# Host-transposed copy of x loaded by DMA in place of the on-chip transposes and PSUM copies that fed the projection

A Trainium2 kernel in raw Bass, reviewed for correctness before it was run.

## The reference

~~~python
import numpy as np
import jax
import jax.numpy as jnp
def _softmax(x, axis=-1):
    return jax.nn.softmax(x, axis=axis)
def _gelu(x):
    return jax.nn.gelu(x, approximate=True)
def _silu(x):
    return jax.nn.silu(x)
def _sigmoid(x):
    return jax.nn.sigmoid(x)
def _layernorm(x, axis=-1, eps=1e-05):
    m = jnp.mean(x, axis=axis, keepdims=True)
    v = jnp.var(x, axis=axis, keepdims=True)
    return (x - m) / jnp.sqrt(v + eps)
def _scatter_add(tgt, idx, src, axis=0):
    return tgt.at[idx].add(src)
def _segment_sum(src, seg, n):
    return jax.ops.segment_sum(src, seg, n)
kernel_name = 'mk_cond_resid_d2_seqx_r4_1a945f'
def setup_inputs(seed: int=0):
    np.random.seed(seed)
    _w = jnp.asarray
    def _rec_inputs():
        import jax
        import jax.numpy as jnp
        _rk = jax.random.key(seed)
        x = -7.109e-05 + 0.9999 * jax.random.normal(jax.random.fold_in(_rk, 1), (32, 256, 256), jnp.float32)
        _lenS = 256 - jax.random.randint(jax.random.fold_in(_rk, 7), (32,), 0, max(1, 256 // 4) + 1, jnp.int32)
        _lenS2 = 256 - jax.random.randint(jax.random.fold_in(_rk, 8), (32,), 0, max(1, 256 // 4) + 1, jnp.int32)
        itok_B_0_3 = jax.random.randint(jax.random.fold_in(_rk, 11), (32,), 0, 4, jnp.int32)
        itok_B_0_2 = jax.random.randint(jax.random.fold_in(_rk, 12), (32,), 0, 3, jnp.int32)
        return (x, itok_B_0_3, itok_B_0_2)
    x, itok_B_0_3, itok_B_0_2 = _rec_inputs()
    def _L0_cond_setup():
        import jax, jax.numpy as jnp
        import numpy as np
        D = 256
        RANK = 16
        ALPHA = 16.0
        SCALING = ALPHA / RANK
        N_LANG = 4
        B, S = (32, 512)
        key = jax.random.key(seed)
        k1, k2, k3, k4, k5 = jax.random.split(key, 5)
        x = jax.random.normal(k1, (B, S, D), dtype=jnp.float32)
        language_ids = jax.random.randint(k2, (B,), 0, N_LANG, dtype=jnp.int32)
        lora_A = jax.random.normal(k3, (N_LANG, RANK, D), dtype=jnp.float32) * 0.02
        lora_B = jax.random.normal(k4, (N_LANG, D, RANK), dtype=jnp.float32) * 0.02
        lang_embed = jax.random.normal(k5, (N_LANG, D), dtype=jnp.float32) * 0.02
        return {'x': x, 'language_ids': language_ids, 'lora_A': lora_A, 'lora_B': lora_B, 'lang_embed': lang_embed}
    _L0_cond_all = _L0_cond_setup()
    _L0_cond_in = {k: v for k, v in _L0_cond_all.items() if k in ('lora_A', 'lora_B', 'lang_embed')}
    del _L0_cond_all
    def _L1_cond_setup():
        import jax, jax.numpy as jnp
        import numpy as np
        NEG_INF = -1e+30
        key = jax.random.key(seed)
        k1, k2, k3, k4, k5 = jax.random.split(key, 5)
        B, S, D, A = (16, 256, 256, 64)
        hidden = jax.random.normal(k1, (B, S, D), dtype=jnp.float32)
        W1 = jax.random.normal(k2, (D, A), dtype=jnp.float32) / np.sqrt(D)
        b1 = jax.random.normal(k3, (A,), dtype=jnp.float32) * 0.01
        v = jax.random.normal(k4, (A,), dtype=jnp.float32) / np.sqrt(A)
        prompt_type_ids = jax.random.randint(k5, (B,), 0, 3, dtype=jnp.int32)
        return {'hidden': hidden, 'W1': W1, 'b1': b1, 'v': v, 'prompt_type_ids': prompt_type_ids}
    _L1_cond_all = _L1_cond_setup()
    _L1_cond_in = {k: v for k, v in _L1_cond_all.items() if k in ('W1', 'b1', 'v')}
    del _L1_cond_all
    return {'x': x, 'itok_B_0_3': itok_B_0_3, 'itok_B_0_2': itok_B_0_2, 'L0_cond_lora_A': _L0_cond_in['lora_A'], 'L0_cond_lora_B': _L0_cond_in['lora_B'], 'L0_cond_lang_embed': _L0_cond_in['lang_embed'], 'L1_cond_W1': _L1_cond_in['W1'], 'L1_cond_b1': _L1_cond_in['b1'], 'L1_cond_v': _L1_cond_in['v']}
def reference(x, itok_B_0_3, itok_B_0_2, L0_cond_lora_A, L0_cond_lora_B, L0_cond_lang_embed, L1_cond_W1, L1_cond_b1, L1_cond_v):
    import jax
    import jax.numpy as jnp
    def _L0_cond_ref(x, language_ids, lora_A, lora_B, lang_embed):
        import jax, jax.numpy as jnp
        import numpy as np
        D = 256
        RANK = 16
        ALPHA = 16.0
        SCALING = ALPHA / RANK
        N_LANG = 4
        B, S = (32, 512)
        A = lora_A[language_ids]
        Bm = lora_B[language_ids]
        emb = lang_embed[language_ids]
        t = jnp.einsum('bsd,brd->bsr', x, A)
        lora_out = jnp.einsum('bsr,bdr->bsd', t, Bm) * SCALING
        return lora_out + emb[:, None, :]
    def _L1_cond_ref(hidden, W1, b1, v, prompt_type_ids):
        import jax, jax.numpy as jnp
        import numpy as np
        NEG_INF = -1e+30
        B, S, D = hidden.shape
        attn_in = jnp.tanh(jnp.einsum('bsd,da->bsa', hidden, W1) + b1)
        scores = jnp.einsum('bsa,a->bs', attn_in, v)
        idx = jnp.arange(S)
        j = idx[:, None]
        l = idx[None, :]
        prefix_m = l <= j
        postfix_m = l >= j
        cloze_m = l != j
        pt = prompt_type_ids[:, None, None]
        mask = jnp.where(pt == 0, prefix_m[None], jnp.where(pt == 1, postfix_m[None], cloze_m[None]))
        masked_scores = jnp.where(mask, scores[:, None, :], NEG_INF)
        p = jax.nn.softmax(masked_scores, axis=-1)
        cnt = jnp.sum(mask, axis=-1).astype(hidden.dtype)
        pooled = jnp.einsum('bjl,bld->bjd', p, hidden) / cnt[..., None]
        return pooled
    x = x + _L0_cond_ref(x, itok_B_0_3, L0_cond_lora_A, L0_cond_lora_B, L0_cond_lang_embed)
    x = x + _L1_cond_ref(x, L1_cond_W1, L1_cond_b1, L1_cond_v, itok_B_0_2)
    return x
_drawn_inputs = setup_inputs
def setup_inputs(seed=0):
    import zlib
    import numpy as np
    out = dict(_drawn_inputs(seed))
    spreads = {}
    factors = {'L0_cond_lang_embed': 2.87, 'L1_cond_W1': 4.349, 'L1_cond_b1': 8.0, 'L1_cond_v': 4.502}
    for name, (base, spread) in spreads.items():
        noise = np.random.default_rng([zlib.crc32(name.encode()), seed]).standard_normal(out[name].shape)
        drawn = base * np.exp(spread * noise) if base else spread * noise
        out[name] = jnp.asarray(drawn.astype(out[name].dtype))
    for name, factor in factors.items():
        out[name] = (out[name] * factor).astype(out[name].dtype)
    return out
~~~

## The kernel before

This version passed the check below.

~~~python
import concourse.bass as bass
from concourse import mybir
from contextlib import ExitStack
def lora_prompt_pool_kernel(
    nc: bass.Bass,
    x: bass.AP,
    prompt_type: bass.AP,
    language: bass.AP,
    lora_A: bass.AP,
    lora_B: bass.AP,
    lang_embed: bass.AP,
    W1: bass.AP,
    b1: bass.AP,
    v: bass.AP,
    out: bass.AP,
):
    fp32 = mybir.dt.float32
    bf16 = mybir.dt.bfloat16
    f32r = mybir.dt.float32r
    i32 = mybir.dt.int32
    ALU = mybir.AluOpType
    ACT = mybir.ActivationFunctionType
    B, S, D = x.shape
    L, R, _ = lora_A.shape
    A = W1.shape[1]
    P = 128
    NS = S // P
    ND = D // P
    NT = 3
    U = 8
    V = 4
    T0 = A
    REP = 3
    TL = T0 + (REP - 1) * R
    M = T0 + REP * R
    K = M + 2
    DZ = D + 2
    NEG = -1e30
    BIG = 1e38
    LOG2E = 1.4426950408889634
    ROUND = 12582912.0
    LN2_HI = 0.693359375
    LN2_LO = -2.12194440e-4
    LN2 = 0.6931471805599453
    NUDGE = 6e-5
    x_v = x.rearrange("b (c p) d -> b p c d", p=P)
    out_v = out.rearrange("b (c p) d -> b p c d", p=P)
    ctx = ExitStack()
    with ctx:
        def sb(name, shape, dt=fp32):
            return ctx.enter_context(nc.sbuf_tensor(name, shape, dt))
        def sem(name):
            return ctx.enter_context(nc.semaphore(name))
        x_in = sb("x_in", [P, U, NS, D])
        x1 = sb("x1", [P, B, NS, DZ])
        xT = sb("xT", [P, 2, ND, S])
        tanh = sb("tanh", [2 * A, V, S])
        tT = sb("tT", [P, V, S], f32r)
        q = sb("q", [P, V, NS, S], f32r)
        yh = sb("yh", [P, V, NS, DZ], f32r)
        yl = sb("yl", [P, V, NS, DZ], f32r)
        o = sb("o", [P, V, NS, D])
        wall = sb("wall", [P, L, ND, M])
        wallB = sb("wallB", [P, L, D])
        wsel = sb("wsel", [P, V, ND, M])
        wselB = sb("wselB", [P, V, D], f32r)
        mask = sb("mask", [P, NT, NS, S], bf16)
        pick = sb("pick", [P, B, P], bf16)
        picked = sb("picked", [P, B])
        ident = sb("ident", [P, P])
        identb = sb("identb", [P, P], bf16)
        ones = sb("ones", [P, P])
        spare = sb("spare", [P, 1])
        lAn = sb("lAn", [L * R, D])
        lB = sb("lB", [P, L * ND, R])
        lBx = sb("lBx", [P, L * ND, P])
        hB = sb("hB", [P, L * D], f32r)
        rB = sb("rB", [P, L * D])
        w1 = sb("w1", [P, ND, A])
        own = sb("own", [L * R, L])
        G = sb("G", [L * R, L, A])
        b1r = sb("b1r", [1, A])
        v_sb = sb("v_sb", [2 * A, 1])
        v_hot = sb("v_hot", [2 * A, B // 2, B])
        v_row = sb("v_row", [2 * A, V, P])
        emb = sb("emb", [L, D])
        embT = sb("embT", [P, ND * L])
        biasL = sb("biasL", [L, A])
        bias = sb("bias", [A, B])
        ids_i = sb("ids_i", [P, 2, B], i32)
        ids = sb("ids", [P, 2, B])
        lang_hot = sb("lang_hot", [L, B])
        part = sb("part", [P, 1])
        low = sb("low", [P, 1])
        sign = sb("sign", [P, 1])
        cnt_t = sb("cnt_t", [P, NT, NS])
        cnt = sb("cnt", [P, B, NS])
        hot = sb("hot", [P, NT, B])
        type_i = sb("type_i", [B, 1], i32)
        type_r = sb("type_r", [B, 1])
        hot_r = sb("hot_r", [B, NT])
        cap = sb("cap", [B, NT])
        s_row = sb("s_row", [B, S])
        s_col = sb("s_col", [P, NS, B])
        n_col = sb("n_col", [P, NS, B])
        f_col = sb("f_col", [P, NS, B])
        g_col = sb("g_col", [P, NS, B])
        q_bias = sb("q_bias", [P, NS, B])
        n_row = sb("n_row", [B, S])
        pre = sb("pre", [B, S + 1])
        suf = sb("suf", [B, S + 1])
        m = sb("m", [B, 2, S])
        parts = sb("parts", [P, S], bf16)
        zc = sb("zc", [P, 2, NS])
        rz = sb("rz", [P, 2, NS])
        psum = ctx.enter_context(nc.psum_tensor("psum", [P, 8, 512], fp32))
        bank = [psum[:, i, :] for i in range(8)]
        xT_ps = [bank[0], bank[1]]
        proj_ps = [bank[2], bank[3]]
        lora_ps = [bank[4], bank[5]]
        score_ps = bank[6]
        work_ps = bank[7]
        arg_ps = [bank[0], bank[1]]
        pool_ps = [psum[:, 2:4, :], psum[:, 6:8, :]]
        core_loaded = sem("core_loaded")
        v_loaded = sem("v_loaded")
        more_loaded = sem("more_loaded")
        ident_ready = sem("ident_ready")
        consts = sem("consts")
        pick_ready = sem("pick_ready")
        mask_ready = sem("mask_ready")
        link_d = sem("link_d")
        small_T = sem("small_T")
        G_ready = sem("G_ready")
        folded = sem("folded")
        lBx_ready = sem("lBx_ready")
        B_T = sem("B_T")
        wall_ready = sem("wall_ready")
        rB_ready = sem("rB_ready")
        hB_ready = sem("hB_ready")
        wallB_ready = sem("wallB_ready")
        bias_L = sem("bias_L")
        bias_ready = sem("bias_ready")
        x_loaded = [sem(f"x_loaded{u}") for u in range(U)]
        transposed = sem("transposed")
        xT_ready = sem("xT_ready")
        w_selected = sem("w_selected")
        v_selected = sem("v_selected")
        b_selected = sem("b_selected")
        projected = sem("projected")
        tanh_ready = sem("tanh_ready")
        th_ready = sem("th_ready")
        t_ready = sem("t_ready")
        lora_done = sem("lora_done")
        scored = sem("scored")
        x1_ready = sem("x1_ready")
        s_row_ready = sem("s_row_ready")
        s_col_done = sem("s_col_done")
        link_row = sem("link_row")
        link_col = sem("link_col")
        f_ready = sem("f_ready")
        g_ready = sem("g_ready")
        max_ready = sem("max_ready")
        arg_ready = sem("arg_ready")
        q_ready = sem("q_ready")
        yh_ready = sem("yh_ready")
        yl_ready = sem("yl_ready")
        pooled = sem("pooled")
        z_ready = sem("z_ready")
        r_ready = sem("r_ready")
        o_ready = [sem(f"o_ready{j}") for j in range(NS)]
        stored = [sem(f"stored{k}") for k in range(V)]
        N_CORE, N_MORE = 5, 4
        block = ctx.enter_context(nc.Block())
        def exists(i, u):
            return not isinstance(i, int) or 0 <= i + u < B
        def reused(i, u, slots):
            return not isinstance(i, int) or i + u >= slots
        def of(t, i, u):
            if isinstance(i, int) or u < 0:
                return t[:, bass.ds(i + u, 1)]
            return t[:, u:][:, bass.ds(i, 1)]
        def over(eng, body):
            for u in range(U):
                body(0, u)
            with eng.Fori(U, B - 2 * U + 1, U) as i:
                for u in range(U):
                    body(i, u)
            for u in range(U):
                body(B - U, u)
        @block.sync
        def _(sp):
            for dst, src in (
                (lB[:, 0:L, :], lora_B[:, 0:P, :].rearrange("l p r -> p l r")),
                (lB[:, L:2 * L, :], lora_B[:, P:2 * P, :].rearrange("l p r -> p l r")),
                (w1[:], W1.rearrange("(c p) a -> p c a", p=P)),
            ):
                sp.dma_start(dst, src).then_inc(core_loaded, 16)
            for k, src in enumerate((language, prompt_type)):
                sp.dma_start(ids_i[:, k, :], src.rearrange("(a n) -> a n", a=1).to_broadcast([P, B])).then_inc(more_loaded, 16)
            def load(i, u):
                b = i + u
                if reused(i, u, U):
                    sp.wait_ge(x1_ready, b - U + 1)
                sp.dma_start(x_in[:, u % U, :, :], x_v[bass.ds(b, 1), :, :, :].rearrange("b p c d -> (b p) c d")
                             ).then_inc(x_loaded[u % U], 16)
            over(sp, load)
            def store(i, u):
                b = i + u
                if isinstance(i, int) and b == B - 1:
                    for j in range(NS):
                        sp.wait_ge(o_ready[j], B)
                        sp.dma_start(out[b, j * P:(j + 1) * P, :], o[:, u % V, j, :]).then_inc(stored[u % V], 16)
                    return
                sp.wait_ge(o_ready[NS - 1], b + 1)
                sp.dma_start(out_v[bass.ds(b, 1), :, :, :].rearrange("b p c d -> (b p) c d"), o[:, u % V, :, :]
                             ).then_inc(stored[u % V], 16)
            over(sp, store)
            for k in range(V):
                sp.wait_ge(stored[k], 16 * (B // V + (k == V - 1)))
        @block.gpsimd
        def _(pool):
            nc.gpsimd.memset(ones[:], 1.0).then_inc(consts, 1)
            pool.wait_ge(consts, 1)
            for dst in (ident, identb):
                nc.gpsimd.affine_select(out=dst[:], in_=ones[:], compare_op=ALU.is_equal, fill=0.0, base=0,
                                        pattern=[[-1, P]], channel_multiplier=1).then_inc(ident_ready, 1)
            nc.gpsimd.affine_select(out=own[:], in_=ones[0:L * R, 0:L], compare_op=ALU.is_ge, fill=0.0, base=0,
                                    pattern=[[-R, L]], channel_multiplier=1).then_inc(consts, 1)
            pool.wait_ge(consts, 2)
            nc.gpsimd.affine_select(out=own[:], in_=own[:], compare_op=ALU.is_ge, fill=0.0, base=R - 1,
                                    pattern=[[R, L]], channel_multiplier=-1).then_inc(ident_ready, 1)
            nc.gpsimd.iota(part[:], pattern=[[0, 1]], base=0, channel_multiplier=1,
                           allow_small_or_imprecise_dtypes=True)
            nc.gpsimd.memset(low[:], 0.0)
            nc.gpsimd.memset(v_row[:], 0.0)
            nc.gpsimd.memset(mask[:], 0.0)
            nc.gpsimd.memset(parts[:], 0.0).then_inc(consts, 1)
            pool.wait_ge(consts, 3)
            nc.gpsimd.affine_select(out=low[:], in_=low[:], compare_op=ALU.not_equal, fill=1.0, base=-(K - 1),
                                    pattern=[[0, 1]], channel_multiplier=1).then_inc(consts, 1)
            pool.wait_ge(consts, 4)
            nc.gpsimd.affine_select(out=sign[:], in_=ones[:, 0:1], compare_op=ALU.is_ge, fill=0.0, base=-(T0 + R),
                                    pattern=[[0, 1]], channel_multiplier=1).then_inc(consts, 1)
            pool.wait_ge(consts, 5)
            nc.gpsimd.affine_select(out=sign[:], in_=sign[:], compare_op=ALU.is_ge, fill=0.0, base=T0 + 2 * R - 1,
                                    pattern=[[0, 1]], channel_multiplier=-1).then_inc(consts, 1)
            pool.wait_ge(consts, 6)
            nc.gpsimd.tensor_tensor(low[:], low[:], sign[:], ALU.add).then_inc(consts, 1)
            pool.wait_ge(consts, 7)
            nc.gpsimd.tensor_scalar(sign[:], low[:], -2.0, 1.0, ALU.mult, ALU.add).then_inc(consts, 1)
            pool.wait_ge(v_loaded, 16 * 2)
            for h in range(2):
                if h == 1:
                    pool.wait_ge(consts, 9)
                nc.gpsimd.affine_select(out=v_hot[h * A:(h + 1) * A, :, :],
                                        in_=v_sb[h * A:(h + 1) * A, :].rearrange("p (a c) -> p a c", a=1).to_broadcast([A, B // 2, B]),
                                        compare_op=ALU.is_equal, fill=0.0, base=h, pattern=[[2, B // 2], [-1, B]],
                                        channel_multiplier=0).then_inc(consts, 1)
            pool.wait_ge(consts, 10)
            for c in range(NS):
                for t, base, step in ((0, c * P + 1, 1), (1, S - c * P, -1), (2, S - 1, 0)):
                    nc.gpsimd.iota(cnt_t[:, t, c:c + 1], pattern=[[0, 1]], base=base, channel_multiplier=step,
                                   allow_small_or_imprecise_dtypes=True)
            nc.gpsimd.memset(x1[:, :, :, D:DZ], 1.0).then_inc(consts, 1)
            pool.wait_ge(consts, NCONST)
            def mask_part(n):
                c, t = n // NT, n % NT
                compare, base, step = ((ALU.is_ge, -c * P, 1), (ALU.is_ge, c * P, -1), (ALU.not_equal, c * P, -1))[t]
                nc.gpsimd.affine_select(out=mask[:, t, c, :], in_=mask[:, t, c, :], compare_op=compare, fill=NEG,
                                        base=base, pattern=[[step, S]], channel_multiplier=-step).then_inc(mask_ready, 1)
            def select(i, u):
                b = i + u
                lang = pool.value_load(of(ids_i[0:1, 0, :], i, u), min_val=0, max_val=L - 1)
                if isinstance(i, int) and b == 0:
                    pool.wait_ge(wall_ready, 3)
                if reused(i, u, V):
                    pool.wait_ge(projected, b - V + 1)
                nc.gpsimd.tensor_copy(wsel[:, u % V, :, :], wall[:, bass.ds(lang, 1), :, :].rearrange("p a c n -> p (a c) n")
                                      ).then_inc(w_selected, 1)
                if u % 2 == 0:
                    if reused(i, u, 2 * V):
                        pool.wait_ge(scored, b - 2 * V + 2)
                    pool.wait_ge(w_selected, b + 1)
                    nc.gpsimd.tensor_copy(v_row[:, u // 2 % V, 0:B], v_hot[:].rearrange("p k n -> p (k n)")[:, bass.ds(b * (B // 2), B)]
                                          ).then_inc(v_selected, 2)
                if isinstance(i, int) and i == 0 and u < NT * NS:
                    mask_part(u)
            pool.wait_ge(more_loaded, 16 * N_MORE)
            over(pool, select)
        @block.tensor
        def _(pe):
            def transpose(i, u):
                b = i + u
                pe.wait_ge(x_loaded[u % U], i * (16 // U) + 16 * (u // U + 1))
                if reused(i, u, 2):
                    pe.wait_ge(xT_ready, b - 1)
                for c in range(ND):
                    for s in range(NS):
                        last = nc.tensor.transpose(xT_ps[u % 2][:, c * S + s * P:c * S + (s + 1) * P],
                                                   x_in[:, u % U, s, c * P:(c + 1) * P], ident[:])
                last.then_inc(transposed, 1)
            def project(i, u):
                b = i + u
                pe.wait_ge(xT_ready, b + 1)
                pe.wait_ge(w_selected, b + 1)
                if reused(i, u, 2):
                    pe.wait_ge(tanh_ready, b - 1)
                    pe.wait_ge(t_ready, b - 1)
                for c in range(ND):
                    last = nc.tensor.matmul(proj_ps[u % 2][0:M, 0:S], wsel[:, u % V, c, :],
                                            xT[:, u % 2, c, :], start=(c == 0), stop=(c == ND - 1))
                last.then_inc(projected, 1)
            def expand(i, u):
                b = i + u
                pe.wait_ge(t_ready, b + 1)
                pe.wait_ge(b_selected, b + 1)
                if reused(i, u, 2):
                    pe.wait_ge(x1_ready, b - 1)
                for s in range(NS):
                    last = nc.tensor.matmul(lora_ps[u % 2][:, s * D:(s + 1) * D], tT[:, u % V, s * P:(s + 1) * P],
                                            wselB[:, u % V, :], start=True, stop=True)
                last.then_inc(lora_done, 1)
            def score(i, u):
                b = i + u
                pe.wait_ge(tanh_ready, b + 1)
                pe.wait_ge(v_selected, b + 1)
                first, final = (isinstance(i, int) and i + u == n for n in (1, B - 1))
                nc.tensor.matmul(score_ps[:, 0:S], v_row[:, u // 2 % V, :], tanh[:, u // 2 % V, :],
                                 start=first, stop=final).then_inc(scored, 2)
            def keep_warm(n):
                for _ in range(n):
                    nc.tensor.matmul(bank[6][:, 0:P], ident[:], ones[:], start=True, stop=True)
            W = work_ps
            pe.wait_ge(ident_ready, 1)
            keep_warm(9)
            pe.wait_ge(core_loaded, 16 * N_CORE)
            pe.wait_ge(ident_ready, 3)
            for c in range(ND):
                nc.tensor.matmul(W[0:L * R, 192:192 + A], lB[:, c * L:(c + 1) * L, :].rearrange("p l r -> p (l r)"), w1[:, c, :],
                                 start=(c == 0), stop=(c == ND - 1))
            for c in range(ND):
                nc.tensor.transpose(bank[1][:, 64 * c:64 * c + L * R], lAn[:, c * P:(c + 1) * P], ident[0:L * R, 0:L * R])
                last = nc.tensor.transpose(W[:, 128 + L * c:128 + L * (c + 1)], emb[:, c * P:(c + 1) * P], ident[0:L, 0:L])
            last.then_inc(small_T, 1)
            keep_warm(2)
            pe.wait_ge(G_ready, 1)
            for c in range(ND):
                nc.tensor.matmul(bank[2 + c][:, 0:L * A], lAn[:, c * P:(c + 1) * P],
                                 G[:].rearrange("k l a -> k (l a)"), start=True, stop=True).then_inc(folded, 1)
            transpose(0, 0)
            pe.wait_ge(more_loaded, 16 * N_MORE)
            pe.wait_ge(lBx_ready, 1)
            for c in range(ND):
                nc.tensor.matmul(bank[6][0:L, B:B + A], embT[:, c * L:(c + 1) * L], w1[:, c, :], start=(c == 0), stop=False)
            nc.tensor.matmul(bank[6][0:L, B:B + A], ones[0:1, 0:L], b1r[:], start=False, stop=True).then_inc(bias_L, 1)
            for l in range(L):
                for c in range(ND):
                    last = nc.tensor.transpose(bank[4 + l // 2][:, (l % 2) * D + c * P:(l % 2) * D + (c + 1) * P],
                                               lBx[:, c * L + l, :], ident[:])
            last.then_inc(B_T, 1)
            pe.wait_ge(bias_L, 2)
            nc.tensor.matmul(bank[6][0:A, 0:B], biasL[:], lang_hot[:], start=True, stop=True).then_inc(bias_L, 1)
            pe.wait_ge(wall_ready, 3)
            def step(i, u):
                if exists(i, u + 1):
                    transpose(i, u + 1)
                project(i, u)
                if exists(i, u - 2):
                    expand(i, u - 2)
                    if u % 2 == 1:
                        score(i, u - 2)
            over(pe, step)
            score(B - U, U - 1)
            expand(B - U, U - 2)
            pe.wait_ge(s_row_ready, 1)
            for s in range(NS):
                last = nc.tensor.transpose(work_ps[:, s * B:(s + 1) * B], s_row[:, s * P:(s + 1) * P], ident[0:B, 0:B])
            last.then_inc(s_col_done, 1)
            keep_warm(16)
            pe.wait_ge(mask_ready, NT * NS)
            pe.wait_ge(pick_ready, U)
            def argument(i, u):
                b = i + u
                kind = pe.value_load(of(ids_i[0:1, 1, :], i, u), min_val=0, max_val=NT - 1)
                if isinstance(i, int) and b == 0:
                    pe.wait_ge(max_ready, 1)
                if reused(i, u, 2):
                    pe.wait_ge(q_ready, b - 1)
                nc.tensor.matmul(arg_ps[u % 2][:, :], identb[:],
                                 mask[:, bass.ds(kind, 1), :, :].rearrange("p a c n -> p (a c n)"),
                                 start=True, stop=False)
                for s in range(NS):
                    last = nc.tensor.matmul(arg_ps[u % 2][:, s * S:(s + 1) * S],
                                            of(pick, i, u).rearrange("p a n -> p (a n)"),
                                            parts[:], start=False, stop=(s == NS - 1))
                last.then_inc(arg_ready, 1)
            def pool_rows(i, u):
                b = i + u
                pe.wait_ge(q_ready, b + 1)
                pe.wait_ge(yl_ready, b + 1)
                for j in range(NS):
                    if reused(i, u, 2):
                        pe.wait_ge(o_ready[j], b - 1)
                    for s in range(NS):
                        for k, part_y in enumerate((yh, yl)):
                            last = nc.tensor.matmul(pool_ps[u % 2][:, j, 0:DZ], q[:, u % V, s, j * P:(j + 1) * P],
                                                    part_y[:, u % V, s, :], start=(s + k == 0), stop=(s + k == NS))
                last.then_inc(pooled, 1)
            argument(0, 0)
            argument(0, 1)
            def row_step(i, u):
                if exists(i, u + 2):
                    argument(i, u + 2)
                pool_rows(i, u)
                if isinstance(i, int) and i + u == 0:
                    expand(B - U, U - 1)
            over(pe, row_step)
        @block.scalar
        def _(act):
            for dst, src in (
                (lAn[:], lora_A.rearrange("l r d -> (l r) d")),
                (emb[:], lang_embed),
            ):
                act.dma_start(dst, src).then_inc(core_loaded, 16)
            act.wait_ge(consts, 1)
            nc.scalar.activation(spare[:], ones[:, 0:1], ACT.Tanh)
            for h in range(2):
                act.dma_start(v_sb[h * A:(h + 1) * A, :], v.rearrange("(a o) -> a o", o=1)).then_inc(v_loaded, 16)
            for dst, src in (
                (b1r[:], b1.rearrange("(o a) -> o a", o=1)),
                (type_i[:], prompt_type.rearrange("(n a) -> n a", a=1)),
            ):
                act.dma_start(dst, src).then_inc(more_loaded, 16)
            def copy_xT(i, u):
                b = i + u
                act.wait_ge(transposed, b + 1)
                if reused(i, u, 2):
                    act.wait_ge(projected, b - 1)
                nc.scalar.copy(xT[:, u % 2, :, :].rearrange("p c n -> p (c n)"), xT_ps[u % 2][:]).then_inc(xT_ready, 1)
            act.wait_ge(small_T, 1)
            for k in range(REP):
                last = nc.scalar.copy(wall[:, :, :, A + k * R:A + (k + 1) * R],
                                      bank[1][:, 0:128].rearrange("p (c l r) -> p l c r", c=ND, l=L))
            last.then_inc(wall_ready, 1)
            copy_xT(0, 0)
            act.wait_ge(B_T, 1)
            nc.scalar.copy(hB[:, 0:2 * D], bank[4][:]).then_inc(hB_ready, 1)
            act.wait_ge(bias_L, 3)
            nc.scalar.copy(bias[:], bank[6][0:A, 0:B]).then_inc(bias_ready, 1)
            copy_xT(0, 1)
            act.wait_ge(rB_ready, 1)
            nc.scalar.copy(hB[:, 2 * D:4 * D], bank[5][:]).then_inc(hB_ready, 1)
            act.wait_ge(bias_ready, 1)
            def high_t(i, u):
                b = i + u
                act.wait_ge(projected, b + 1)
                if reused(i, u, V):
                    act.wait_ge(lora_done, b - V + 1)
                nc.scalar.copy(tT[T0:M, u % V, :], proj_ps[u % 2][T0:M, 0:S]).then_inc(th_ready, 1)
            def squash(i, u):
                b = i + u
                act.wait_ge(projected, b + 1)
                if reused(i, u, 2 * V):
                    act.wait_ge(scored, b - 2 * V + 2 - u % 2)
                nc.scalar.activation(tanh[u % 2 * A:(u % 2 + 1) * A, u // 2 % V, :], proj_ps[u % 2][0:A, 0:S], ACT.Tanh,
                                     bias=of(bias, i, u)).then_inc(tanh_ready, 1)
            def step(i, u):
                if exists(i, u + 1) and not (isinstance(i, int) and i + u == 0):
                    copy_xT(i, u + 1)
                if isinstance(i, int) and i + u == B - 1:
                    squash(i, u)
                    high_t(i, u)
                else:
                    high_t(i, u)
                    squash(i, u)
            over(act, step)
            act.wait_ge(f_ready, 1)
            nc.scalar.activation(g_col[:], f_col[:], ACT.Exp).then_inc(g_ready, 1)
            act.wait_ge(g_ready, 1)
            def high_y(i, u):
                b = i + u
                if reused(i, u, V):
                    act.wait_ge(pooled, b - V + 1)
                if isinstance(i, int) and i + u >= B - 3:
                    act.wait_ge(x1_ready, b + 1)
                for s in range(NS):
                    last = nc.scalar.activation(yh[:, u % V, s, :], of(x1[:, :, s, :], i, u).rearrange("p a d -> p (a d)"),
                                                ACT.Copy, scale=of(g_col[:, s, :], i, u))
                last.then_inc(yh_ready, 1)
            def powers(i, u):
                b = i + u
                act.wait_ge(arg_ready, b + 1)
                if reused(i, u, V):
                    act.wait_ge(pooled, b - V + 1)
                for s in range(NS):
                    last = nc.scalar.activation(q[:, u % V, s, :], arg_ps[u % 2][:, s * S:(s + 1) * S], ACT.Exp,
                                                bias=of(q_bias[:, s, :], i, u), scale=LN2)
                last.then_inc(q_ready, 1)
            high_y(0, 0)
            powers(0, 0)
            high_y(0, 1)
            powers(0, 1)
            high_y(0, 2)
            def row_step(i, u):
                if exists(i, u + 2):
                    powers(i, u + 2)
                if exists(i, u + 3):
                    high_y(i, u + 3)
            over(act, row_step)
        @block.vector
        def _(dve):
            chain = [0]
            def link(ins):
                chain[0] += 1
                ins.then_inc(link_d, 1)
                dve.wait_ge(link_d, chain[0])
            W = work_ps
            nc.vector.memset(tT[:].bitcast(fp32), 1.0)
            nc.vector.memset(pre[:, 0:1], -BIG)
            nc.vector.memset(suf[:, S:S + 1], -BIG)
            link(nc.vector.memset(lBx[:], 0.0))
            dve.wait_ge(ident_ready, 2)
            nc.vector.tensor_tensor(picked[:], ident[:, 0:B], ident[:, B:2 * B], ALU.add)
            dve.wait_ge(core_loaded, 16 * N_CORE)
            for k in range(REP):
                nc.vector.tensor_copy(lBx[:, :, T0 + k * R:T0 + (k + 1) * R], lB[:])
            dve.wait_ge(small_T, 1)
            dve.wait_ge(ident_ready, 3)
            nc.vector.tensor_tensor(G[:], W[0:L * R, 192:192 + A].rearrange("p (l a) -> p l a", l=1).to_broadcast([L * R, L, A]),
                                    own[:].rearrange("p (l a) -> p l a", a=1).to_broadcast([L * R, L, A]), ALU.mult
                                    ).then_inc(G_ready, 1)
            link(nc.vector.tensor_copy(embT[:], W[:, 128:128 + ND * L]))
            nc.vector.tensor_copy(lBx[:, :, M:K], embT[:].rearrange("p (k a) -> p k a", a=1).to_broadcast([P, L * ND, 2])
                                  ).then_inc(lBx_ready, 1)
            for c in range(ND):
                dve.wait_ge(folded, c + 1)
                nc.vector.tensor_tensor(wall[:, :, c, 0:A], bank[2 + c][:, 0:L * A].rearrange("p (l a) -> p l a", l=L),
                                        w1[:, c:c + 1, :].to_broadcast([P, L, A]), ALU.add).then_inc(wall_ready, 1)
            dve.wait_ge(more_loaded, 16 * N_MORE)
            link(nc.vector.tensor_copy(ids[:], ids_i[:]))
            dve.wait_ge(bias_L, 1)
            nc.vector.tensor_copy(biasL[:], bank[6][0:L, B:B + A])
            dve.wait_ge(consts, 8)
            nc.vector.tensor_scalar(lang_hot[:], ids[0:L, 0, :], part[0:L, :], None, ALU.is_equal).then_inc(bias_L, 1)
            dve.wait_ge(B_T, 1)
            nc.vector.tensor_scalar(rB[:, 2 * D:4 * D], bank[5][:], low[:], None, ALU.mult).then_inc(rB_ready, 1)
            dve.wait_ge(hB_ready, 1)
            nc.vector.tensor_scalar(rB[:, 0:2 * D], bank[4][:], low[:], None, ALU.mult).then_inc(rB_ready, 1)
            dve.wait_ge(hB_ready, 2)
            dve.wait_ge(rB_ready, 2)
            nc.vector.scalar_tensor_tensor(wallB[:].rearrange("p l d -> p (l d)"), hB[:].bitcast(fp32),
                                           sign[:], rB[:], ALU.mult, ALU.add).then_inc(wallB_ready, 1)
            def types(part_of_it):
                if part_of_it == 0:
                    nc.vector.tensor_copy(type_r[:], type_i[:])
                    for t in range(NT):
                        last = nc.vector.tensor_single_scalar(hot[:, t, :], ids[:, 1, :], float(t), op=ALU.is_equal)
                    link(last)
                elif part_of_it == 1:
                    for t in range(NT):
                        last = nc.vector.tensor_single_scalar(hot_r[:, t:t + 1], type_r[:], float(t), op=ALU.is_equal)
                    link(last)
                    for t, forbidden in ((0, 1), (1, 0), (2, 2)):
                        last = nc.vector.tensor_scalar(cap[:, t:t + 1], hot_r[:, forbidden:forbidden + 1], -2 * BIG, BIG,
                                                       ALU.mult, ALU.add)
                    link(last)
                else:
                    t = part_of_it - 2
                    for c in range(NS):
                        if t == 0:
                            last = nc.vector.tensor_scalar(cnt[:, :, c], hot[:, t, :], cnt_t[:, t, c:c + 1], None, ALU.mult)
                        else:
                            last = nc.vector.scalar_tensor_tensor(cnt[:, :, c], hot[:, t, :], cnt_t[:, t, c:c + 1],
                                                                  cnt[:, :, c], ALU.mult, ALU.add)
                    link(last)
            def pick_part(n):
                group = slice(n * B // U, (n + 1) * B // U)
                nc.vector.tensor_scalar(pick[:, group, :], picked[:, group].rearrange("p (b a) -> p b a", a=1
                                                                                      ).to_broadcast([P, B // U, P]),
                                        -1.0, None, ALU.mult).then_inc(pick_ready, 1)
            def select_B(i, u):
                b = i + u
                lang = dve.value_load(of(ids_i[0:1, 0, :], i, u), min_val=0, max_val=L - 1)
                if reused(i, u, V):
                    dve.wait_ge(lora_done, b - V + 1)
                nc.vector.tensor_copy(wselB[:, u % V, :], wallB[:, bass.ds(lang, 1), :].rearrange("p a n -> p (a n)")
                                      ).then_inc(b_selected, 1)
            dve.wait_ge(wallB_ready, 1)
            def low_t(i, u):
                b = i + u
                dve.wait_ge(th_ready, b + 1)
                nc.vector.tensor_tensor(tT[TL:M, u % V, :], proj_ps[u % 2][TL:M, 0:S], tT[TL:M, u % V, :].bitcast(fp32),
                                        ALU.subtract).then_inc(t_ready, 1)
            def add_lora(i, u):
                b = i + u
                dve.wait_ge(lora_done, b + 1)
                nc.vector.tensor_tensor(of(x1[:, :, :, 0:D], i, u).rearrange("p a c d -> p (a c) d"),
                                        lora_ps[u % 2][:].rearrange("p (c d) -> p c d", c=NS),
                                        x_in[:, u % U, :, :], ALU.add).then_inc(x1_ready, 1)
            def step(i, u):
                if isinstance(i, int) and i + u == B - 1:
                    return
                low_t(i, u)
                select_B(i, u)
                if isinstance(i, int) and i == 0 and 2 <= u < 2 + NT + 2:
                    types(u - 2)
                elif isinstance(i, int) and (i > 0 or u == U - 1):
                    pick_part(u)
                if exists(i, u - 2):
                    add_lora(i, u - 2)
            dve.wait_ge(consts, NCONST)
            over(dve, step)
            def low_y(i, u, s):
                b = i + u
                if s == 0:
                    dve.wait_ge(yh_ready, b + 1)
                    if reused(i, u, V):
                        dve.wait_ge(pooled, b - V + 1)
                ins = nc.vector.scalar_tensor_tensor(yl[:, u % V, s, :], of(x1[:, :, s, :], i, u).rearrange("p a d -> p (a d)"),
                                                     of(g_col[:, s, :], i, u), yh[:, u % V, s, :].bitcast(fp32),
                                                     ALU.mult, ALU.subtract)
                if s == NS - 1:
                    ins.then_inc(yl_ready, 1)
            dve.wait_ge(scored, B)
            row, col = link_row, link_col
            nc.vector.tensor_scalar(n_row[:], score_ps[0:B, 0:S], LOG2E, ROUND, ALU.mult, ALU.add).then_inc(row, 1)
            nc.vector.tensor_copy(s_row[:], score_ps[0:B, 0:S]).then_inc(s_row_ready, 1)
            dve.wait_ge(row, 1)
            nc.vector.tensor_scalar(n_row[:], n_row[:], ROUND, None, ALU.subtract).then_inc(row, 1)
            dve.wait_ge(row, 2)
            nc.vector.tensor_tensor_scan(pre[:, 1:S + 1], n_row[:], cap[:, 0:1].to_broadcast([B, S]), -BIG, ALU.max, ALU.min
                                         ).then_inc(row, 1)
            dve.wait_ge(s_col_done, 1)
            nc.vector.tensor_copy(s_col[:].rearrange("p s b -> p (s b)"), work_ps[:, 0:NS * B]).then_inc(col, 1)
            nc.vector.tensor_tensor_scan(suf[:, S - 1::-1], n_row[:, ::-1], cap[:, 1:2].to_broadcast([B, S]), -BIG, ALU.max, ALU.min
                                         ).then_inc(row, 1)
            dve.wait_ge(col, 1)
            nc.vector.tensor_scalar(n_col[:], s_col[:], LOG2E, ROUND, ALU.mult, ALU.add).then_inc(col, 1)
            dve.wait_ge(row, 4)
            nc.vector.tensor_tensor(m[:, 0, :], pre[:, 0:S], suf[:, 1:S + 1], ALU.max).then_inc(row, 1)
            dve.wait_ge(col, 2)
            nc.vector.tensor_scalar(n_col[:], n_col[:], ROUND, None, ALU.subtract).then_inc(col, 1)
            dve.wait_ge(col, 3)
            nc.vector.scalar_tensor_tensor(f_col[:], n_col[:], -LN2_HI, s_col[:], ALU.mult, ALU.add).then_inc(col, 1)
            nc.vector.tensor_scalar(q_bias[:], n_col[:], LN2, NUDGE, ALU.mult, ALU.add)
            dve.wait_ge(col, 4)
            nc.vector.scalar_tensor_tensor(f_col[:], n_col[:], -LN2_LO, f_col[:], ALU.mult, ALU.add).then_inc(f_ready, 1)
            dve.wait_ge(row, 5)
            nc.vector.scalar_tensor_tensor(m[:, 1, :], n_row[:], cap[:, 2:3], m[:, 0, :], ALU.min, ALU.max).then_inc(row, 1)
            dve.wait_ge(row, 6)
            nc.vector.tensor_copy(parts[0:B, :], m[:, 1, :]).then_inc(row, 1)
            dve.wait_ge(row, 7)
            nc.vector.tensor_tensor(parts[B:2 * B, :], m[:, 1, :], parts[0:B, :], ALU.subtract).then_inc(max_ready, 1)
            low_t(B - U, U - 1)
            dve.wait_ge(g_ready, 1)
            for s in range(NS):
                low_y(0, 0, s)
            select_B(B - U, U - 1)
            add_lora(B - U, U - 3)
            add_lora(B - U, U - 2)
            for s in range(NS):
                low_y(0, 1, s)
            def output(i, u):
                b = i + u
                k = u % 2
                if reused(i, u, V):
                    dve.wait_ge(stored[u % V], i * (16 // V) + 16 * (u // V))
                dve.wait_ge(pooled, b + 1)
                nc.vector.tensor_tensor(zc[:, k, :], pool_ps[k][:, :, D], of(cnt, i, u).rearrange("p a c -> p (a c)"),
                                        ALU.mult).then_inc(z_ready, 1)
                if exists(i, u + 2):
                    low_y(i, u + 2, 0)
                dve.wait_ge(z_ready, b + 1)
                nc.vector.reciprocal(rz[:, k, :], zc[:, k, :]).then_inc(r_ready, 1)
                if exists(i, u + 2):
                    low_y(i, u + 2, 1)
                dve.wait_ge(r_ready, b + 1)
                for j in range(NS):
                    nc.vector.scalar_tensor_tensor(o[:, u % V, j, :], pool_ps[k][:, j, 0:D], rz[:, k, j:j + 1],
                                                   of(x1[:, :, j, 0:D], i, u).rearrange("p a d -> p (a d)"),
                                                   ALU.mult, ALU.add).then_inc(o_ready[j], 1)
            def row_step(i, u):
                output(i, u)
                if isinstance(i, int) and i + u == 1:
                    add_lora(B - U, U - 1)
            over(dve, row_step)
NCONST = 11
_INS = ['x', 'itok_B_0_2', 'itok_B_0_3', 'L0_cond_lora_A', 'L0_cond_lora_B', 'L0_cond_lang_embed',
        'L1_cond_W1', 'L1_cond_b1', 'L1_cond_v']
def kernel(**inputs):
    import numpy as _np
    import concourse.bacc as _bacc
    from concourse import mybir as _mybir
    from concourse.bass_utils import run_bass_kernel_spmd as _run
    nc = _bacc.Bacc("TRN2", target_bir_lowering=False, num_devices=1)
    arrays, args = {}, []
    for name in _INS:
        a = _np.ascontiguousarray(inputs[name])
        arrays[f"in_{name}"] = a
        args.append(nc.dram_tensor(f"in_{name}", a.shape, _mybir.dt.from_np(a.dtype), kind="ExternalInput").ap())
    out = nc.dram_tensor("out", inputs["x"].shape, _mybir.dt.float32, kind="ExternalOutput").ap()
    lora_prompt_pool_kernel(nc, *args, out)
    r = _run(nc, [arrays], core_ids=[0])
    return r.results[0]["out"]
~~~

## The change

The projection needs x with the model dimension on partitions. The earlier version made that layout with four TensorE transposes and one ScalarE copy per batch row. This version prepares `x_t` on the host with shape `[B, 128, ND, S]` and streams it into an eight-slot `xT` ring beside the `x_in` loads, with one semaphore per slot. TensorE then runs only the real matmuls, ScalarE loses one PSUM copy per row, and PSUM banks 0 and 1 stay free during the first phase.

~~~diff
--- before.py
+++ after.py
@@ -3,8 +3,9 @@
 from contextlib import ExitStack
 def lora_prompt_pool_kernel(
     nc: bass.Bass,
     x: bass.AP,
+    x_t: bass.AP,
     prompt_type: bass.AP,
     language: bass.AP,
     lora_A: bass.AP,
     lora_B: bass.AP,
@@ -52,9 +53,9 @@
         def sem(name):
             return ctx.enter_context(nc.semaphore(name))
         x_in = sb("x_in", [P, U, NS, D])
         x1 = sb("x1", [P, B, NS, DZ])
-        xT = sb("xT", [P, 2, ND, S])
+        xT = sb("xT", [P, U, ND, S])
         tanh = sb("tanh", [2 * A, V, S])
         tT = sb("tT", [P, V, S], f32r)
         q = sb("q", [P, V, NS, S], f32r)
         yh = sb("yh", [P, V, NS, DZ], f32r)
@@ -114,9 +115,8 @@
         zc = sb("zc", [P, 2, NS])
         rz = sb("rz", [P, 2, NS])
         psum = ctx.enter_context(nc.psum_tensor("psum", [P, 8, 512], fp32))
         bank = [psum[:, i, :] for i in range(8)]
-        xT_ps = [bank[0], bank[1]]
         proj_ps = [bank[2], bank[3]]
         lora_ps = [bank[4], bank[5]]
         score_ps = bank[6]
         work_ps = bank[7]
@@ -141,10 +141,9 @@
         wallB_ready = sem("wallB_ready")
         bias_L = sem("bias_L")
         bias_ready = sem("bias_ready")
         x_loaded = [sem(f"x_loaded{u}") for u in range(U)]
-        transposed = sem("transposed")
-        xT_ready = sem("xT_ready")
+        xT_loaded = [sem(f"xT_loaded{u}") for u in range(U)]
         w_selected = sem("w_selected")
         v_selected = sem("v_selected")
         b_selected = sem("b_selected")
         projected = sem("projected")
@@ -201,8 +200,10 @@
             def load(i, u):
                 b = i + u
                 if reused(i, u, U):
                     sp.wait_ge(x1_ready, b - U + 1)
+                sp.dma_start(xT[:, u % U, :, :], x_t[bass.ds(b, 1), :, :, :].rearrange("b p c n -> (b p) c n")
+                             ).then_inc(xT_loaded[u % U], 16)
                 sp.dma_start(x_in[:, u % U, :, :], x_v[bass.ds(b, 1), :, :, :].rearrange("b p c d -> (b p) c d")
                              ).then_inc(x_loaded[u % U], 16)
             over(sp, load)
             def store(i, u):
@@ -289,28 +290,18 @@
             pool.wait_ge(more_loaded, 16 * N_MORE)
             over(pool, select)
         @block.tensor
         def _(pe):
-            def transpose(i, u):
-                b = i + u
-                pe.wait_ge(x_loaded[u % U], i * (16 // U) + 16 * (u // U + 1))
-                if reused(i, u, 2):
-                    pe.wait_ge(xT_ready, b - 1)
-                for c in range(ND):
-                    for s in range(NS):
-                        last = nc.tensor.transpose(xT_ps[u % 2][:, c * S + s * P:c * S + (s + 1) * P],
-                                                   x_in[:, u % U, s, c * P:(c + 1) * P], ident[:])
-                last.then_inc(transposed, 1)
             def project(i, u):
                 b = i + u
-                pe.wait_ge(xT_ready, b + 1)
+                pe.wait_ge(xT_loaded[u % U], i * (16 // U) + 16 * (u // U + 1))
                 pe.wait_ge(w_selected, b + 1)
                 if reused(i, u, 2):
                     pe.wait_ge(tanh_ready, b - 1)
                     pe.wait_ge(t_ready, b - 1)
                 for c in range(ND):
                     last = nc.tensor.matmul(proj_ps[u % 2][0:M, 0:S], wsel[:, u % V, c, :],
-                                            xT[:, u % 2, c, :], start=(c == 0), stop=(c == ND - 1))
+                                            xT[:, u % U, c, :], start=(c == 0), stop=(c == ND - 1))
                 last.then_inc(projected, 1)
             def expand(i, u):
                 b = i + u
                 pe.wait_ge(t_ready, b + 1)
@@ -347,9 +338,8 @@
             pe.wait_ge(G_ready, 1)
             for c in range(ND):
                 nc.tensor.matmul(bank[2 + c][:, 0:L * A], lAn[:, c * P:(c + 1) * P],
                                  G[:].rearrange("k l a -> k (l a)"), start=True, stop=True).then_inc(folded, 1)
-            transpose(0, 0)
             pe.wait_ge(more_loaded, 16 * N_MORE)
             pe.wait_ge(lBx_ready, 1)
             for c in range(ND):
                 nc.tensor.matmul(bank[6][0:L, B:B + A], embT[:, c * L:(c + 1) * L], w1[:, c, :], start=(c == 0), stop=False)
@@ -362,10 +352,8 @@
             pe.wait_ge(bias_L, 2)
             nc.tensor.matmul(bank[6][0:A, 0:B], biasL[:], lang_hot[:], start=True, stop=True).then_inc(bias_L, 1)
             pe.wait_ge(wall_ready, 3)
             def step(i, u):
-                if exists(i, u + 1):
-                    transpose(i, u + 1)
                 project(i, u)
                 if exists(i, u - 2):
                     expand(i, u - 2)
                     if u % 2 == 1:
@@ -431,25 +419,17 @@
                 (b1r[:], b1.rearrange("(o a) -> o a", o=1)),
                 (type_i[:], prompt_type.rearrange("(n a) -> n a", a=1)),
             ):
                 act.dma_start(dst, src).then_inc(more_loaded, 16)
-            def copy_xT(i, u):
-                b = i + u
-                act.wait_ge(transposed, b + 1)
-                if reused(i, u, 2):
-                    act.wait_ge(projected, b - 1)
-                nc.scalar.copy(xT[:, u % 2, :, :].rearrange("p c n -> p (c n)"), xT_ps[u % 2][:]).then_inc(xT_ready, 1)
             act.wait_ge(small_T, 1)
             for k in range(REP):
                 last = nc.scalar.copy(wall[:, :, :, A + k * R:A + (k + 1) * R],
                                       bank[1][:, 0:128].rearrange("p (c l r) -> p l c r", c=ND, l=L))
             last.then_inc(wall_ready, 1)
-            copy_xT(0, 0)
             act.wait_ge(B_T, 1)
             nc.scalar.copy(hB[:, 0:2 * D], bank[4][:]).then_inc(hB_ready, 1)
             act.wait_ge(bias_L, 3)
             nc.scalar.copy(bias[:], bank[6][0:A, 0:B]).then_inc(bias_ready, 1)
-            copy_xT(0, 1)
             act.wait_ge(rB_ready, 1)
             nc.scalar.copy(hB[:, 2 * D:4 * D], bank[5][:]).then_inc(hB_ready, 1)
             act.wait_ge(bias_ready, 1)
             def high_t(i, u):
@@ -465,10 +445,8 @@
                     act.wait_ge(scored, b - 2 * V + 2 - u % 2)
                 nc.scalar.activation(tanh[u % 2 * A:(u % 2 + 1) * A, u // 2 % V, :], proj_ps[u % 2][0:A, 0:S], ACT.Tanh,
                                      bias=of(bias, i, u)).then_inc(tanh_ready, 1)
             def step(i, u):
-                if exists(i, u + 1) and not (isinstance(i, int) and i + u == 0):
-                    copy_xT(i, u + 1)
                 if isinstance(i, int) and i + u == B - 1:
                     squash(i, u)
                     high_t(i, u)
                 else:
@@ -685,17 +663,20 @@
                 if isinstance(i, int) and i + u == 1:
                     add_lora(B - U, U - 1)
             over(dve, row_step)
 NCONST = 11
-_INS = ['x', 'itok_B_0_2', 'itok_B_0_3', 'L0_cond_lora_A', 'L0_cond_lora_B', 'L0_cond_lang_embed',
+_INS = ['x', 'x_t', 'itok_B_0_2', 'itok_B_0_3', 'L0_cond_lora_A', 'L0_cond_lora_B', 'L0_cond_lang_embed',
         'L1_cond_W1', 'L1_cond_b1', 'L1_cond_v']
 def kernel(**inputs):
     import numpy as _np
     import concourse.bacc as _bacc
     from concourse import mybir as _mybir
     from concourse.bass_utils import run_bass_kernel_spmd as _run
     nc = _bacc.Bacc("TRN2", target_bir_lowering=False, num_devices=1)
     arrays, args = {}, []
+    B, S, D = inputs["x"].shape
+    x_t = _np.asarray(inputs["x"]).reshape(B, S, D // 128, 128).transpose(0, 3, 2, 1)
+    inputs = {**inputs, "x_t": x_t}
     for name in _INS:
         a = _np.ascontiguousarray(inputs[name])
         arrays[f"in_{name}"] = a
         args.append(nc.dram_tensor(f"in_{name}", a.shape, _mybir.dt.from_np(a.dtype), kind="ExternalInput").ap())
~~~

## The check

The check is the build for the chip, then a run in the instruction-level simulator with its race detector on. The run must end, and the outputs must be finite and agree with the reference within bounds. The ways it can end:

A. it passes
B. a data race: two accesses to the same memory (SBUF, PSUM or DRAM) that nothing orders, a PSUM bank conflict among them
C. a semaphore race: a wait that different increments can meet, or an increment or clear that is not ordered with a wait and can change what the wait sees
D. deadlock or hang: instructions wait on each other for ever, whether the build finds the cycle, the simulator stops, or the run times out
E. NaN or inf turns up in an output or on the way
F. wrong values: finite, but they differ from the reference by more than the check allows
G. a read of memory that was never written or still holds another tile's data, or an access out of bounds
H. the build refuses the kernel: no space, an operand or instruction that the hardware rules do not allow, or a check of the builder such as low-precision accumulation
I. the chip stops the program with an error

## The review, before the run

**`x_in` (least trust).** The writer is the SP DMA in `load`, which increments `x_loaded[u % U]` by 16. After the change the only reader is DVE in `add_lora`: `x_in[:, u % U, :, :], ALU.add`.

The old kernel waited on `x_loaded` in one place, `transpose` on PE. DVE inherited that order through transposed, `xT_ready`, projected, `th_ready`, `t_ready` and `lora_done`. The change deletes `transpose` and puts `xT_loaded` in `project`. No engine now waits on `x_loaded`.

`add_lora` still waits only for `dve.wait_ge(lora_done, b + 1)`. That chain leads back to the load of `xT`, which is a different DMA.

Could queue order rescue it? SP issues `xT(b)` and then `x_in(b)`, so completion of `xT(b)` proves nothing about `x_in(b)`. The Trainium skill's page "DMA: Bandwidth & Descriptors" says completion is not FIFO per issuing engine and that only the full semaphore count shows the data has landed.

Suppose FIFO completion is granted anyway. For most rows `add_lora(b)` follows `low_t(b+2)`, which implies `xT(b+2)` has landed, and that DMA was issued after `x_in(b)`. Row 31 escapes even this. `x_in(31)` is the last load, and `add_lora(B - U, U - 1)` runs after `output` of row 1, before any DVE wait on `stored`. Nothing DVE has observed by then was issued behind `x_in(31)`.

The same gap leaves two writes unordered. `load(b)` waits for `x1_ready >= b - U + 1`, which used to imply that the previous load of that slot had landed. That implication is gone.

In time, the read comes about two steps after the load, so values would probably be right and NaN is unlikely. A race detector should still report the unordered DMA write and DVE read.

**`xT` ring.** DMA writes slot b mod 8, and `project` waits for `xT_loaded[u % U]` at `i * (16 // U) + 16 * (u // U + 1)`. That is 16, 32, 48, 64 for i = 0, 8, 16, 24, one load per slot per trip. Reuse waits for `x1_ready >= b - 7`. That follows `add_lora(b-8)`, `expand(b-8)`, `low_t(b-8)`, `high_t(b-8)` and `project(b-8)`. Safe, and each slot has at most one load in flight per semaphore.

**PSUM.**
- Banks 0 and 1: setup uses only bank 1. ScalarE reads it before its `wall_ready` increment, and PE waits for 3. `argument` comes much later. Safe.
- Banks 2 and 3: `project` still waits for `tanh_ready` and `t_ready` at b - 1. These cover `squash`, `high_t` and `low_t` of row b - 2. Setup reads are covered by `wall_ready` 3 (one from ScalarE, two from DVE).
- Banks 4 and 5: `b_selected` follows `wallB`, which follows all `hB` and `rB` reads. Safe.
- Bank 6: the bias read precedes `squash` on ScalarE, and `score` waits for `tanh_ready`. Safe.

**Deadlock.** The removed waits and increments go together: no `transposed` or `xT_ready` wait remains. SP loads rows 0 to 7 without waiting, and later loads need only `x1_ready`. No cycle found.

**Layout.** `reshape(B, S, D // 128, 128).transpose(0, 3, 2, 1)` gives `x_t[b,p,c,n] = x[b,n,128c+p]`, the same as the old transposes. The array is made contiguous, and `_INS` matches the argument order. Numerics are unchanged.

**Space.** `xT` grows from 4 to 16 KiB per partition. The tensors sum to about 198,400 bytes, near 194 KiB. The skill's SBUF page gives about 208 KiB usable on trn2. It fits, though it would not under a 192 KiB cap. Semaphores rise by six net.

Chances: A 4%, B 87%, C 2%, D 1%, E 1%, F 1%, G 1%, H 3%, I 0%.

Forecast: B.

## The result

The version failed with a data race.

~~~text
RaceCondition: Single-core race (core 0)
READ(x_in) without proper synchronization with prior op WRITE(x_in) that updates x_loaded7 to 64, but this READ only waited on x_loaded7 >= 48. The prior op is SDMA packets on HWDGE queue of SP (qSPDynamicHW) engines 0,1,2,3,4,5,6,7,8,9,10,11,12,13,14,15 (#68 on engine 0).
Prior Instruction I-187 :  SP DMACopy out=[dt.float32@x_in_set+3584:[[4096, 128], [256, 2], [1, 256]]] in=[dt.float32@in_x_set+2031616:[[256, 128], [32768, 2], [1, 256]]] queue=qSPDynamicHW mode=Copy oob_is_err=True cce_op=AluOpType.bypass single_packet=False ant_dge_precooked=True  update:S[x_loaded7]+=16
Current Instruction I-3490 : DVE TensorTensor wait:S[lora_done]>=32 out=[dt.float32@x1_set+15996:[[16512, 128], [258, 2], [1, 256]]] in=[dt.float32@psum_set+2560:[[4096, 128], [1, 512]], dt.float32@x_in_set+3584:[[4096, 128], [1, 512]]] op=AluOpType.add  update:S[x1_ready]++1
~~~

## The repair

A later version passed the same check. Against the failing version:

~~~diff
--- before.py
+++ after.py
@@ -573,6 +573,7 @@
             def add_lora(i, u):
                 b = i + u
                 dve.wait_ge(lora_done, b + 1)
+                dve.wait_ge(x_loaded[u % U], i * (16 // U) + 16 * (u // U + 1))
                 nc.vector.tensor_tensor(of(x1[:, :, :, 0:D], i, u).rearrange("p a c d -> p (a c) d"),
                                         lora_ps[u % 2][:].rearrange("p (c d) -> p c d", c=NS),
                                         x_in[:, u % U, :, :], ALU.add).then_inc(x1_ready, 1)
~~~

## Why

**The fault.** `add_lora` on DVE reads `x_in[:, u % U, :, :]`, but waits only for `dve.wait_ge(lora_done, b + 1)`. Before the change, PE's `transpose` read the same `x_in` slot and held the kernel's only wait on `x_loaded`. DVE inherited that order through `transposed`, `xT_ready`, `projected`, `th_ready`, `t_ready` and `lora_done`. The change deletes `transpose` and starts the chain in `project` at `xT_loaded[u % U]`. That semaphore counts another DMA, into another buffer.

**The message in numbers.**
- The DMA reads `in_x_set+2031616`. One row is 256 × 256 = 65,536 elements, so this is row 31.
- It writes `x_in_set+3584` = 7 × 512, which is slot 7. Rows 7, 15, 23 and 31 use that slot, so row 31's load raises `x_loaded7` to 64.
- The reader writes `x1_set+15996` = 31 × 516 and waits for `lora_done>=32`. It is `add_lora(B - U, U - 1)`, row 31.

**Why 48, and why only row 31.** No line of the failing version waits on `x_loaded`, yet the tool credits DVE with 48. It must have derived that from other completions. The reading that fits is queue order: SP issues `xT(b)`, `x_in(b)`, `xT(b+1)` and so on, and a completed `xT` vouches for the `x_in` loads issued before it.

- Rows 0 to 28: `add_lora(b)` comes after `low_t(b+2)` in DVE's code. That wait implies that `xT(b+2)` landed, and it was issued after `x_in(b)`.
- Rows 29 and 30: their calls follow `low_t(B - U, U - 1)`, hence `xT(31)`, which is also issued after `x_in(30)`.
- Row 31: `x_in(31)` is issued after `xT(31)` and is the last load. SP issues 5 setup DMAs and 64 loads, 69 in all, so it is number 68 counted from zero, which agrees with `#68 on engine 0`. Only stores follow it on that queue. DVE first waits on `stored` in `output` of row 4, but `add_lora` of row 31 comes right after `output` of row 1.

From `xT(31)` the tool can derive row 23's load of slot 7, which is 48, and no more.

**The repair.** The one added line is `dve.wait_ge(x_loaded[u % U], i * (16 // U) + 16 * (u // U + 1))`, placed before the read. Its values count out at every kind of call:
- `add_lora(24, 7)`, row 31: 48 + 16 = 64.
- `add_lora(8, -2)`, row 6: slot 6, 16 + 0 = 16, that slot's first load.
- `add_lora(24, -2)`, row 22: slot 6, 48 + 0 = 48, its third load.

The next load of a slot waits for `x1_ready` of the row that used it, so each semaphore has at most one load in flight. The count is therefore exact. DVE now starts the add only when that row's data has landed, and `x1_ready` again proves that the old load is finished before SP reuses the slot. This cures the fault, since the read now waits for its own producer. The line is the whole difference between the two versions.

**Not settled.** No run shows whether row 31 would have held wrong values. The rule by which the tool reached 48 is inferred from the message and the code.

## On a chip

Nothing in the failing code makes row 31's add wait for its own load, so a late `x_in(31)` would let DVE add row 23's data and store a wrong row 31. The window should be small, because `expand` of row 31 and two `output` calls come in between; no chip run is shown. This rests on the code and on the Trainium skill's "DMA: Bandwidth & Descriptors", by which a count short of the full 16 does not show that a DMA's data has landed; the strongly ordered increments of the later `xT` loads, with all 16 engines in use, would cover the earlier rows.

## The review in hindsight

The review was right, and by the step that decided it: it listed the readers of `x_in` after the change and found that "No engine now waits on `x_loaded`". It then granted queue order and still found row 31 uncovered, which is the row that the tool names.

One step claims too much. It says "completion of `xT(b)` proves nothing about `x_in(b)`", which is true because `x_in(b)` is issued later, but then cites non-FIFO completion as if it dissolved order for every row. The case on that page is a later DMA on one engine after one on sixteen. The message shows `x_in` on engines 0 to 15, and `xT` also has 128 partitions as its outer dimension. By the page's strongly ordered increments, a completed `xT(b+2)` does cover `x_in(b)`. For the same reason "The same gap leaves two writes unordered" is stronger than the evidence: `add_lora(b-8)` ran after a later `xT` had landed.

## What to carry to other kernels

When a change removes an instruction that waited on a load's semaphore, list every other reader of that buffer and find the wait that each one still has. Order that a reader had through a chain of semaphores can vanish when the chain starts from another DMA. Check the last trip by itself: earlier rows may happen to be covered by DMAs issued after them on the same queue and engines, while the final load may have none behind it that the reader waits for.
